# Reordered start of the first chunk: group order, field preparation, kernel-piece schedule, first transposes and whole-pair splitting from pair 4

A Trainium2 kernel in raw Bass, reviewed for correctness before it was run.

## The reference

~~~python
import numpy as np
import jax
import jax.numpy as jnp
def _softmax(x, axis=-1):
    return jax.nn.softmax(x, axis=axis)
def _gelu(x):
    return jax.nn.gelu(x, approximate=True)
def _silu(x):
    return jax.nn.silu(x)
def _sigmoid(x):
    return jax.nn.sigmoid(x)
def _layernorm(x, axis=-1, eps=1e-05):
    m = jnp.mean(x, axis=axis, keepdims=True)
    v = jnp.var(x, axis=axis, keepdims=True)
    return (x - m) / jnp.sqrt(v + eps)
def _scatter_add(tgt, idx, src, axis=0):
    return tgt.at[idx].add(src)
def _segment_sum(src, seg, n):
    return jax.ops.segment_sum(src, seg, n)
kernel_name = 'mk_dlrm_tower_d1_rec_r8_ef8a60'
def setup_inputs(seed: int=0):
    np.random.seed(seed)
    _w = jnp.asarray
    def _rec_inputs():
        import jax
        import jax.numpy as jnp
        _tk = jax.random.key(seed)
        dense_ctx = jax.random.normal(jax.random.fold_in(_tk, 190), (2048, 16), jnp.float32)
        ids = jnp.stack([jax.random.randint(jax.random.fold_in(_tk, 200 + f), (2048,), 0, v, jnp.int32) for f, v in enumerate([125000, 12500, 12500, 1250, 1250, 125000, 12500, 12500, 1000, 125000, 12500, 12500, 1000, 1000, 1250, 12500, 1000, 12500, 1250, 1000, 1000, 1250, 1000, 1250, 1000, 1250, 1000, 1000, 1000, 1250, 1250, 1000])], axis=1)
        tbl_0 = 0.05 * jax.random.normal(jax.random.fold_in(_tk, 500 + 0), (125000, 64), jnp.float32)
        tbl_1 = 0.05 * jax.random.normal(jax.random.fold_in(_tk, 500 + 1), (12500, 64), jnp.float32)
        tbl_2 = 0.05 * jax.random.normal(jax.random.fold_in(_tk, 500 + 2), (12500, 64), jnp.float32)
        tbl_3 = 0.05 * jax.random.normal(jax.random.fold_in(_tk, 500 + 3), (1250, 64), jnp.float32)
        tbl_4 = 0.05 * jax.random.normal(jax.random.fold_in(_tk, 500 + 4), (1250, 64), jnp.float32)
        tbl_5 = 0.05 * jax.random.normal(jax.random.fold_in(_tk, 500 + 5), (125000, 64), jnp.float32)
        tbl_6 = 0.05 * jax.random.normal(jax.random.fold_in(_tk, 500 + 6), (12500, 64), jnp.float32)
        tbl_7 = 0.05 * jax.random.normal(jax.random.fold_in(_tk, 500 + 7), (12500, 64), jnp.float32)
        tbl_8 = 0.05 * jax.random.normal(jax.random.fold_in(_tk, 500 + 8), (1000, 64), jnp.float32)
        tbl_9 = 0.05 * jax.random.normal(jax.random.fold_in(_tk, 500 + 9), (125000, 64), jnp.float32)
        tbl_10 = 0.05 * jax.random.normal(jax.random.fold_in(_tk, 500 + 10), (12500, 64), jnp.float32)
        tbl_11 = 0.05 * jax.random.normal(jax.random.fold_in(_tk, 500 + 11), (12500, 64), jnp.float32)
        tbl_12 = 0.05 * jax.random.normal(jax.random.fold_in(_tk, 500 + 12), (1000, 64), jnp.float32)
        tbl_13 = 0.05 * jax.random.normal(jax.random.fold_in(_tk, 500 + 13), (1000, 64), jnp.float32)
        tbl_14 = 0.05 * jax.random.normal(jax.random.fold_in(_tk, 500 + 14), (1250, 64), jnp.float32)
        tbl_15 = 0.05 * jax.random.normal(jax.random.fold_in(_tk, 500 + 15), (12500, 64), jnp.float32)
        tbl_16 = 0.05 * jax.random.normal(jax.random.fold_in(_tk, 500 + 16), (1000, 64), jnp.float32)
        tbl_17 = 0.05 * jax.random.normal(jax.random.fold_in(_tk, 500 + 17), (12500, 64), jnp.float32)
        tbl_18 = 0.05 * jax.random.normal(jax.random.fold_in(_tk, 500 + 18), (1250, 64), jnp.float32)
        tbl_19 = 0.05 * jax.random.normal(jax.random.fold_in(_tk, 500 + 19), (1000, 64), jnp.float32)
        tbl_20 = 0.05 * jax.random.normal(jax.random.fold_in(_tk, 500 + 20), (1000, 64), jnp.float32)
        tbl_21 = 0.05 * jax.random.normal(jax.random.fold_in(_tk, 500 + 21), (1250, 64), jnp.float32)
        tbl_22 = 0.05 * jax.random.normal(jax.random.fold_in(_tk, 500 + 22), (1000, 64), jnp.float32)
        tbl_23 = 0.05 * jax.random.normal(jax.random.fold_in(_tk, 500 + 23), (1250, 64), jnp.float32)
        tbl_24 = 0.05 * jax.random.normal(jax.random.fold_in(_tk, 500 + 24), (1000, 64), jnp.float32)
        tbl_25 = 0.05 * jax.random.normal(jax.random.fold_in(_tk, 500 + 25), (1250, 64), jnp.float32)
        tbl_26 = 0.05 * jax.random.normal(jax.random.fold_in(_tk, 500 + 26), (1000, 64), jnp.float32)
        tbl_27 = 0.05 * jax.random.normal(jax.random.fold_in(_tk, 500 + 27), (1000, 64), jnp.float32)
        tbl_28 = 0.05 * jax.random.normal(jax.random.fold_in(_tk, 500 + 28), (1000, 64), jnp.float32)
        tbl_29 = 0.05 * jax.random.normal(jax.random.fold_in(_tk, 500 + 29), (1250, 64), jnp.float32)
        tbl_30 = 0.05 * jax.random.normal(jax.random.fold_in(_tk, 500 + 30), (1250, 64), jnp.float32)
        tbl_31 = 0.05 * jax.random.normal(jax.random.fold_in(_tk, 500 + 31), (1000, 64), jnp.float32)
        _rk = jax.random.fold_in(_tk, 7)
        W_top1 = 0.0441942 * jax.random.normal(jax.random.fold_in(_tk, 801), (512, 512), jnp.float32)
        W_top2 = 0.0441942 * jax.random.normal(jax.random.fold_in(_tk, 802), (512, 256), jnp.float32)
        W_top3 = 0.0625 * jax.random.normal(jax.random.fold_in(_tk, 803), (256, 1), jnp.float32)
        b_top1 = jnp.zeros((512,), jnp.float32)
        b_top2 = jnp.zeros((256,), jnp.float32)
        return (dense_ctx, ids, tbl_0, tbl_1, tbl_2, tbl_3, tbl_4, tbl_5, tbl_6, tbl_7, tbl_8, tbl_9, tbl_10, tbl_11, tbl_12, tbl_13, tbl_14, tbl_15, tbl_16, tbl_17, tbl_18, tbl_19, tbl_20, tbl_21, tbl_22, tbl_23, tbl_24, tbl_25, tbl_26, tbl_27, tbl_28, tbl_29, tbl_30, tbl_31, W_top1, b_top1, W_top2, b_top2, W_top3)
    dense_ctx, ids, tbl_0, tbl_1, tbl_2, tbl_3, tbl_4, tbl_5, tbl_6, tbl_7, tbl_8, tbl_9, tbl_10, tbl_11, tbl_12, tbl_13, tbl_14, tbl_15, tbl_16, tbl_17, tbl_18, tbl_19, tbl_20, tbl_21, tbl_22, tbl_23, tbl_24, tbl_25, tbl_26, tbl_27, tbl_28, tbl_29, tbl_30, tbl_31, W_top1, b_top1, W_top2, b_top2, W_top3 = _rec_inputs()
    def _L0_rec_setup():
        import jax, jax.numpy as jnp
        import numpy as np
        B, F, E = (512, 32, 64)
        P = F * (F - 1) // 2
        key = jax.random.key(seed)
        k1, k2 = jax.random.split(key)
        x = jax.random.normal(k1, (B, F, E), dtype=jnp.float32)
        kernel = jax.random.normal(k2, (E, P, E), dtype=jnp.float32) * 0.05
        return {'x': x, 'kernel': kernel}
    _L0_rec_all = _L0_rec_setup()
    _L0_rec_in = {k: v for k, v in _L0_rec_all.items() if k in ('kernel',)}
    del _L0_rec_all
    return {'dense_ctx': dense_ctx, 'ids': ids, 'tbl_0': tbl_0, 'tbl_1': tbl_1, 'tbl_2': tbl_2, 'tbl_3': tbl_3, 'tbl_4': tbl_4, 'tbl_5': tbl_5, 'tbl_6': tbl_6, 'tbl_7': tbl_7, 'tbl_8': tbl_8, 'tbl_9': tbl_9, 'tbl_10': tbl_10, 'tbl_11': tbl_11, 'tbl_12': tbl_12, 'tbl_13': tbl_13, 'tbl_14': tbl_14, 'tbl_15': tbl_15, 'tbl_16': tbl_16, 'tbl_17': tbl_17, 'tbl_18': tbl_18, 'tbl_19': tbl_19, 'tbl_20': tbl_20, 'tbl_21': tbl_21, 'tbl_22': tbl_22, 'tbl_23': tbl_23, 'tbl_24': tbl_24, 'tbl_25': tbl_25, 'tbl_26': tbl_26, 'tbl_27': tbl_27, 'tbl_28': tbl_28, 'tbl_29': tbl_29, 'tbl_30': tbl_30, 'tbl_31': tbl_31, 'W_top1': W_top1, 'b_top1': b_top1, 'W_top2': W_top2, 'b_top2': b_top2, 'W_top3': W_top3, 'L0_rec_kernel': _L0_rec_in['kernel']}
def reference(dense_ctx, ids, tbl_0, tbl_1, tbl_2, tbl_3, tbl_4, tbl_5, tbl_6, tbl_7, tbl_8, tbl_9, tbl_10, tbl_11, tbl_12, tbl_13, tbl_14, tbl_15, tbl_16, tbl_17, tbl_18, tbl_19, tbl_20, tbl_21, tbl_22, tbl_23, tbl_24, tbl_25, tbl_26, tbl_27, tbl_28, tbl_29, tbl_30, tbl_31, W_top1, b_top1, W_top2, b_top2, W_top3, L0_rec_kernel):
    import jax
    import jax.numpy as jnp
    def _L0_rec_ref(x, kernel):
        import jax, jax.numpy as jnp
        import numpy as np
        B, F, E = (512, 32, 64)
        P = F * (F - 1) // 2
        nf = x.shape[1]
        row_idx, col_idx = np.triu_indices(nf, k=1)
        p = x[:, row_idx, :]
        q = x[:, col_idx, :]
        kp = jnp.einsum('bpe,fpe,bpf->bp', p, kernel, q)
        return kp
    e = jnp.stack([tbl_0[ids[:, 0]], tbl_1[ids[:, 1]], tbl_2[ids[:, 2]], tbl_3[ids[:, 3]], tbl_4[ids[:, 4]], tbl_5[ids[:, 5]], tbl_6[ids[:, 6]], tbl_7[ids[:, 7]], tbl_8[ids[:, 8]], tbl_9[ids[:, 9]], tbl_10[ids[:, 10]], tbl_11[ids[:, 11]], tbl_12[ids[:, 12]], tbl_13[ids[:, 13]], tbl_14[ids[:, 14]], tbl_15[ids[:, 15]], tbl_16[ids[:, 16]], tbl_17[ids[:, 17]], tbl_18[ids[:, 18]], tbl_19[ids[:, 19]], tbl_20[ids[:, 20]], tbl_21[ids[:, 21]], tbl_22[ids[:, 22]], tbl_23[ids[:, 23]], tbl_24[ids[:, 24]], tbl_25[ids[:, 25]], tbl_26[ids[:, 26]], tbl_27[ids[:, 27]], tbl_28[ids[:, 28]], tbl_29[ids[:, 29]], tbl_30[ids[:, 30]], tbl_31[ids[:, 31]]], axis=1)
    z = _L0_rec_ref(e, L0_rec_kernel)
    z = z.reshape(z.shape[0], -1)
    h = jnp.concatenate([z, dense_ctx], axis=1)
    h = jnp.maximum(h @ W_top1 + b_top1, 0.0)
    h = jnp.maximum(h @ W_top2 + b_top2, 0.0)
    y = h @ W_top3
    return y
_drawn_inputs = setup_inputs
def setup_inputs(seed=0):
    import zlib
    import numpy as np
    out = dict(_drawn_inputs(seed))
    spreads = {'b_top1': (0.0, 0.1), 'b_top2': (0.0, 0.1)}
    factors = {'tbl_0': 6.413,
     'tbl_1': 5.931,
     'tbl_2': 5.79,
     'tbl_3': 5.841,
     'tbl_4': 4.74,
     'tbl_5': 6.029,
     'tbl_6': 5.631,
     'tbl_7': 5.011,
     'tbl_8': 5.646,
     'tbl_9': 5.807,
     'tbl_10': 5.564,
     'tbl_11': 5.427,
     'tbl_12': 5.258,
     'tbl_13': 5.173,
     'tbl_14': 5.735,
     'tbl_15': 5.652,
     'tbl_16': 5.334,
     'tbl_17': 5.952,
     'tbl_18': 5.013,
     'tbl_19': 5.405,
     'tbl_20': 5.226,
     'tbl_21': 5.622,
     'tbl_22': 5.976,
     'tbl_23': 5.897,
     'tbl_24': 5.938,
     'tbl_25': 5.478,
     'tbl_26': 5.614,
     'tbl_27': 5.534,
     'tbl_28': 5.855,
     'tbl_29': 5.589,
     'tbl_30': 5.66,
     'tbl_31': 6.04}
    for name, (base, spread) in spreads.items():
        noise = np.random.default_rng([zlib.crc32(name.encode()), seed]).standard_normal(out[name].shape)
        drawn = base * np.exp(spread * noise) if base else spread * noise
        out[name] = jnp.asarray(drawn.astype(out[name].dtype))
    for name, factor in factors.items():
        out[name] = (out[name] * factor).astype(out[name].dtype)
    return out
~~~

## The kernel before

This version passed the check below.

~~~python
from contextlib import ExitStack
import concourse.bass as bass
from concourse import mybir
F32 = mybir.dt.float32
F32R = mybir.dt.float32r
I32 = mybir.dt.int32
ALU = mybir.AluOpType
ACT = mybir.ActivationFunctionType
B, F, E = 2048, 32, 64
DENSE, H1, H2 = 16, 512, 256
P = 128
N = 512
CHUNKS = B // N
TILES = N // P
PAIRS = F // 2
AC_SLOT, AD_SLOT = PAIRS, PAIRS + 1
FOURS = F // 4
SLOTS = PAIRS + 2
def group_list():
    special = {m: [(4 * m + 1, AC_SLOT, m), (4 * m + 2, AD_SLOT, m)] for m in range(FOURS)}
    ac, ad = special[0]
    groups = [ac, (2, 2, None), (2, 3, None), ad, (3, 0, None), (3, 2, None), (3, 3, None)]
    ac, ad = special[1]
    groups += [(4, 0, None), (4, 4, None), (5, 0, None), (5, 4, None), ac]
    groups += [ad, (6, 0, None), (6, 4, None), (7, 0, None), (7, 2, None), (7, 4, None)]
    groups += [(j, k, None) for j in (8, 9) for k in (0, 1)]
    for j in range(10, F):
        if j % 4 == 2:
            groups += [(j, k, None) for k in range(2)] + special[j // 4]
            groups += [(j, k, None) for k in range(2, j // 2 - 1)]
        else:
            groups += [(j, k, None) for k in range(j // 2)]
    kept = [(F - 5, k, None) for k in range(PAIRS - 3 - KEPT, PAIRS - 3)]
    groups = [g for g in groups if g not in kept]
    groups.remove(special[FOURS - 1][0])
    at = groups.index((F - 2, 0, None))
    groups[at:at] = [special[FOURS - 1][0]] + kept
    soon = [(F - 1, k, None) for k in range(4)]
    groups = [g for g in groups if g not in soon]
    at = groups.index((F - 2, EARLY_LAST, None))
    return groups[:at] + soon + groups[at:]
KEPT = 8
EARLY_LAST = 5
def slot_of(group):
    return group[1]
def field_pairs(group):
    j, s, m = group
    if m is None:
        return (2 * s, j), (2 * s + 1, j)
    return (4 * m, j), (4 * m + (2 if s == AC_SLOT else 3), j)
GROUPS = group_list()
DUOS = len(GROUPS) // 2
QUADS = len(GROUPS) // 4
DUO = [sorted(GROUPS[2 * d:2 * d + 2], key=slot_of) for d in range(DUOS)]
Z_QUADS = P // 8
Z_BANKS = -(-QUADS // Z_QUADS)
SUM_ROWS = 2 * (QUADS - (Z_BANKS - 1) * Z_QUADS)
PIECE = 1024
PIECE_GROUPS = PIECE // (2 * E)
PIECES = len(GROUPS) // PIECE_GROUPS
STAGES, LATE_STAGES = 4, 2
EARLY = PIECES - STAGES
BORROWED_SLOT = PAIRS - LATE_STAGES * PIECE // N
ROW_RING = 4
HALF_RING = 4
def half_slots():
    slots = {}
    for j in range(1, F):
        if j % 4 >= 2 and j < F - 2:
            slots[j] = j % 4 - 2
        elif j < 20:
            slots[j] = 3 - j % 4
        else:
            slots[j] = 2 + j % 2
    return slots
HALF_SLOT = half_slots()
def predecessor(j):
    here = [i for i in range(1, j) if HALF_SLOT[i] == HALF_SLOT[j]]
    if here:
        return here[-1], 0
    return [i for i in range(1, F) if HALF_SLOT[i] == HALF_SLOT[j]][-1], 1
def stage_of(p):
    if p < EARLY:
        return p % STAGES, p // STAGES + 1
    return STAGES + (p - EARLY) % LATE_STAGES, (p - EARLY) // LATE_STAGES + 1
def duos_where(test):
    return [d for d in range(DUOS) if any(test(g) for g in DUO[d])]
FIRST_MOVING = {j: duos_where(lambda g: g[0] == j)[0] for j in range(1, F)}
LAST_MOVING = {j: duos_where(lambda g: g[0] == j)[-1] for j in range(1, F)}
LAST_READ = {s: duos_where(lambda g: g[1] == s or g[2] == s // 2)[-1] for s in range(PAIRS)}
SPECIAL_DUO = {m: duos_where(lambda g: g[2] == m)[-1] for m in range(FOURS)}
TOGETHER = 6
LENT = (4,)
STEPS = [(2, 3), (1,)] + [(2 * q, 2 * q + 1) for q in range(2, PAIRS)]
RANK = {j: r + 1 for r, j in enumerate(j for step in STEPS for j in step)}
FIRST_USE = {q: duos_where(lambda g: g[0] // 2 == q or (g[1] if g[2] is None else 2 * g[2] + 1) == q)[0]
             for q in range(PAIRS)}
FIRST_DUO = {q: min(FIRST_MOVING[2 * q], FIRST_MOVING[2 * q + 1]) for q in range(2, PAIRS)}
FIRST_DUO[PAIRS - 1] = FIRST_MOVING[F - 2]
def split_schedule():
    at = {}
    for q in range(2, PAIRS):
        free = max([0] + [LAST_MOVING[i] + 1 for i, last_chunk in map(predecessor, (2 * q, 2 * q + 1))
                          if not last_chunk])
        even = free + 1 + (free + 1) % 2
        first = FIRST_DUO[q]
        at[2 * q] = even if even < first else max(min(free, first), min(even, first - 1))
        at[2 * q + 1] = max(at[2 * q], min(at[2 * q] + 2, FIRST_MOVING[2 * q + 1] - 1))
        if q <= 5:
            for j in (2 * q, 2 * q + 1):
                at[j] = max(LAST_MOVING[predecessor(j)[0]] + 1, FIRST_DUO[q] - 3 + j % 2) if q > 2 else 1
    return at
SPLIT_BEFORE = split_schedule()
TURN_BEFORE = {q: FIRST_DUO[q - 3] if q > 5 else q - 4 for q in range(4, PAIRS)}
FIRST_TURN = {q: FIRST_DUO[q - 2] if q in LENT else min(FIRST_USE[q] - 3, SPLIT_BEFORE[2 * q] - 2)
              for q in range(4, PAIRS)}
NEXT_LATE = {LAST_READ[0] + 3: 2, LAST_READ[0] + 4: 3}
FIRST_NEXT_TURN = {FIRST_TURN[PAIRS - 1] + 1: 0, FIRST_TURN[PAIRS - 1] + 2: 1, **NEXT_LATE}
NEXT_TURN = {FIRST_DUO[PAIRS - 3]: 0, FIRST_DUO[PAIRS - 2]: 1, **NEXT_LATE}
NEXT_SPLIT = {LAST_READ[0] + 4: 2, LAST_READ[0] + 6: 3, LAST_MOVING[F - 2] + 3: 1}
STARTING = [8, 14, 20, 20]
SECOND = 22
LAST_PIECES = BORROWED_SLOT - 1
PIECES_BY = {q: min(PIECES, SECOND - (SECOND - PIECES) * (q - 2) // (LAST_PIECES - 2)) for q in range(2, PAIRS)}
def piece_schedule():
    at = {p: (p - STARTING[-1]) // 2 for p in range(STARTING[-1], SECOND)}
    for q in range(3, PAIRS):
        start, end = SPLIT_BEFORE[2 * q - 1] + 2, SPLIT_BEFORE[2 * q + 1] + 2
        pieces = range(PIECES_BY[q - 1], PIECES_BY[q])
        for n, p in enumerate(pieces):
            at[p] = start + n * (end - start) // len(pieces)
    return at
PIECE_BEFORE = piece_schedule()
SPILL_BEFORE = {0: 5, 1: 7, 2: FOURS}
COPY_BEFORE = {kb: DUO[2 * (Z_QUADS * (kb + 1) + 1)][-1][0] // 2 + 2 for kb in range(Z_BANKS - 1)}
def z_rows():
    rows, dense = [], 0
    for kb in range(Z_BANKS):
        for r in range(P):
            column_tile, s, half = r // 32, r % 32 // 2, r % 2
            quad = kb * Z_QUADS + s
            if quad < QUADS:
                group = DUO[2 * quad + column_tile // 2][column_tile % 2]
                rows.append(field_pairs(group)[half])
            else:
                rows.append(dense)
                dense += 1
    return rows
def dlrm_tower(nc, ids, tables, pair_kernel, dense, w1, b1, w2, b2, w3, z_dram, out):
    with ExitStack() as ctx:
        def psum(name, shape):
            return ctx.enter_context(nc.psum_tensor(name, shape, F32))
        def sem(name):
            return ctx.enter_context(nc.semaphore(name))
        place = [-(-nc.sbuf_base // 32) * 32]
        def sb(name, shape, dt, at=place):
            width = 4
            for s in shape[1:]:
                width *= s
            t = nc.alloc_sbuf_tensor_at(name, shape, dt, offset=at[0])
            at[0] += -(-width // 32) * 32
            return t
        kernel_at = place[0]
        freed = [place[0]]
        kernel_sb = sb("kernel_sb", [P, len(GROUPS), 2 * E], F32R)
        staged = [nc.alloc_sbuf_tensor_at(f"staged{i}", [P, PIECE], F32, offset=kernel_at + (EARLY + i) * 4 * PIECE)
                  for i in range(STAGES)]
        multiplier = sb("multiplier", [P, SLOTS, N], F32)
        rows = sb("rows", [P, ROW_RING, TILES, 2, E], F32)
        halves = sb("halves", [P, HALF_RING, 2, N], F32R)
        products = sb("products", [P, 4, 2, N], F32)
        sums = sb("sums", [P, N], F32)
        idx = sb("idx", [P, TILES, F], I32)
        identity = sb("identity", [P, P], F32)
        selector = sb("selector", [P, 62], F32)
        w1_sb = sb("w1_sb", [P, 4, H1], F32, freed)
        w2_sb = sb("w2_sb", [P, 4, H2], F32, freed)
        w3_sb = sb("w3_sb", [P, 2, 32], F32, freed)
        b1_sb = sb("b1_sb", [P, 4], F32, freed)
        b2_sb = sb("b2_sb", [P, 2], F32, freed)
        z_sb = sb("z_sb", [P, CHUNKS, Z_BANKS, N], F32, freed)
        h1_sb = sb("h1_sb", [P, 2, 4, N], F32, freed)
        h2_sb = sb("h2_sb", [P, CHUNKS, 2, N], F32, freed)
        y_sb = sb("y_sb", [P, N], F32, freed)
        freed_duo = -(-(freed[0] - kernel_at) // (4 * 2 * E * 2))
        y_ps = [psum(f"y_ps{i}", [P, 2, N]) for i in range(2)]
        sum_ps = [psum(f"sum_ps{i}", [P, N]) for i in range(2)]
        turned = [psum(f"turned{i}", [P, N]) for i in range(2)]
        ids_landed = sem("ids_landed")
        rows_landed = [sem(f"rows_landed{i}") for i in range(ROW_RING)]
        pool_passed = sem("pool_passed")
        sync_passed = sem("sync_passed")
        identity_cleared = sem("identity_cleared")
        identity_made = sem("identity_made")
        selector_cleared = sem("selector_cleared")
        selector_made = sem("selector_made")
        kernel_landed = [sem(f"kernel_landed{i}") for i in range(STAGES + LATE_STAGES)]
        kernel_high = sem("kernel_high")
        kernel_split = sem("kernel_split")
        pair_turned = sem("pair_turned")
        pair_stored = sem("pair_stored")
        special_stored = sem("special_stored")
        field_high = sem("field_high")
        field_split = sem("field_split")
        field_ready = sem("field_ready")
        field_moved = sem("field_moved")
        duo_ready = sem("duo_ready")
        duo_multiplied = sem("duo_multiplied")
        quad_summed = sem("quad_summed")
        bank_copied = sem("bank_copied")
        bank_spilled = sem("bank_spilled")
        dense_placed = sem("dense_placed")
        weights_landed = sem("weights_landed")
        z_landed = [sem(f"z_landed{c}") for c in range(CHUNKS)]
        h1_ready = sem("h1_ready")
        h1_kept = sem("h1_kept")
        h2_ready = sem("h2_ready")
        h2_kept = sem("h2_kept")
        y_ready = sem("y_ready")
        y_kept = sem("y_kept")
        out_written = sem("out_written")
        SPILLED = (Z_BANKS - 1 + 4) * 16
        def loaded(p, lo, hi):
            stage = stage_of(p)[0]
            if stage < STAGES:
                return staged[stage][lo:hi, :]
            at = BORROWED_SLOT + (stage - STAGES) * PIECE // N
            return multiplier[lo:hi, at:at + PIECE // N, :].rearrange("p s n -> p (s n)")
        def kept(p, lo, hi):
            return kernel_sb[lo:hi, p * PIECE_GROUPS:(p + 1) * PIECE_GROUPS, :].rearrange("p g e -> p (g e)")
        block = ctx.enter_context(nc.Block())
        @block.gpsimd
        def _(pool):
            def make_identity():
                nc.gpsimd.memset(identity[:], 0.0).then_inc(identity_cleared, 1)
                pool.wait_ge(identity_cleared, 1)
                nc.gpsimd.affine_select(out=identity[:], in_=identity[:], compare_op=ALU.not_equal, fill=1.0, base=0,
                                        pattern=[[-1, P]], channel_multiplier=1).then_inc(identity_made, 1)
            def gather(c, first):
                if not first:
                    for s in range(ROW_RING):
                        pool.wait_ge(rows_landed[s], c * (PAIRS // ROW_RING) * 2 * TILES * 16)
                        pool.sem_inc(pool_passed, 1)
                src = ids[:, 0] if first else ids[:, bass.ds(c, 1)].rearrange("p o t f -> p (o t) f")
                pool.dma_start(idx[:], src).then_inc(ids_landed, 16)
                if first:
                    make_identity()
                pool.wait_ge(ids_landed, c * 16 + 16)
                pool.sem_inc(pool_passed, 1)
                for q in range(PAIRS):
                    if not first or q >= ROW_RING:
                        pool.wait_ge(pair_turned, c * PAIRS + (q - ROW_RING + 1))
                        pool.sem_inc(pool_passed, 1)
                    for h in range(2):
                        j = 2 * q + h
                        for t in range(TILES):
                            pool.indirect_dma_start(rows[:, q % ROW_RING, t, h, :], None, tables[j],
                                                    bass.IndirectOffsetOnAxis(ap=idx[:, t, j:j + 1], axis=0)
                                                    ).then_inc(rows_landed[q % ROW_RING], 16)
            gather(0, True)
            with pool.Fori(1, CHUNKS) as c:
                gather(c, False)
        @block.sync
        def _(sp):
            def load(p):
                stage, uses = stage_of(p)
                if uses > 1:
                    sp.wait_ge(kernel_split, p + 1 - (STAGES if p < EARLY else LATE_STAGES))
                for half in range(2):
                    sp.dma_start(loaded(p, half * E, half * E + E), pair_kernel[p]).then_inc(kernel_landed[stage], 16)
            def special(c, m, first):
                sp.wait_ge(pair_stored, c * PAIRS + 2 * m + 2)
                sp.sem_inc(sync_passed, 1)
                if m:
                    sp.wait_ge(duo_multiplied, c * DUOS + SPECIAL_DUO[m - 1] + 1)
                elif not first:
                    sp.wait_ge(duo_multiplied, (c - 1) * DUOS + SPECIAL_DUO[FOURS - 1] + 1)
                low, high = slice(0, E), slice(E, P)
                for slot, source in ((AC_SLOT, low), (AD_SLOT, high)):
                    sp.dma_start(multiplier[low, slot, :], multiplier[low, 2 * m, :]).then_inc(special_stored, 16)
                    sp.dma_start(multiplier[high, slot, :], multiplier[source, 2 * m + 1, :]).then_inc(special_stored, 16)
            def spill(c, kb):
                sp.wait_ge(bank_copied, c * Z_BANKS + kb + 1)
                if kb < Z_BANKS - 1:
                    sp.dma_start(z_dram[kb, :, bass.ds(c * N, N)], sums[:]).then_inc(bank_spilled, 16)
                else:
                    for q in range(4):
                        sp.dma_start(z_dram[kb, q * 32:q * 32 + SUM_ROWS, bass.ds(c * N, N)],
                                     sums[q * 32:q * 32 + SUM_ROWS, :]).then_inc(bank_spilled, 16)
            def chunk(c, first):
                loads = 0
                for m in range(FOURS):
                    if first:
                        for p in range(loads, PIECES_BY[2 * m + 1] if m else STARTING[-1]):
                            load(p)
                            loads = p + 1
                    for kb in range(Z_BANKS - 1):
                        if SPILL_BEFORE[kb] == m:
                            spill(c, kb)
                    special(c, m, first)
                    if m == 3 and not first:
                        spill(c - 1, Z_BANKS - 1)
                spill(c, Z_BANKS - 2)
            chunk(0, True)
            for q in range(4):
                sp.dma_start(z_dram[Z_BANKS - 1, q * 32 + SUM_ROWS:q * 32 + 32, :],
                             dense[q * 4:q * 4 + 4, :]).then_inc(dense_placed, 16)
            with sp.Fori(1, CHUNKS) as c:
                chunk(c, False)
            sp.wait_ge(duo_ready, (CHUNKS - 1) * DUOS + freed_duo)
            for dst, src in ((w1_sb, w1), (w2_sb, w2), (w3_sb, w3), (b1_sb, b1), (b2_sb, b2)):
                sp.dma_start(dst[:], src).then_inc(weights_landed, 16)
            sp.wait_ge(dense_placed, 4 * 16)
            for c in range(CHUNKS):
                if c == CHUNKS - 1:
                    spill(c, Z_BANKS - 1)
                sp.wait_ge(bank_spilled, (c + 1) * SPILLED)
                sp.dma_start(z_sb[:, c], z_dram[:, :, c * N:c * N + N].rearrange("k p n -> p k n")).then_inc(z_landed[c], 16)
            sp.wait_ge(y_kept, 1)
            sp.dma_start(out.rearrange("o (c n) -> (o c) n", n=N), y_sb[0:P:32, :]).then_inc(out_written, 16)
            sp.wait_ge(out_written, 16)
        @block.tensor
        def _(pe):
            def turn(c, q, first):
                pe.wait_ge(rows_landed[q % ROW_RING], (c * (PAIRS // ROW_RING) + q // ROW_RING + 1) * 2 * TILES * 16)
                if q >= 2 or not first:
                    pe.wait_ge(pair_stored, c * PAIRS + q - 1)
                for t in range(TILES):
                    last = nc.tensor.transpose(turned[q % 2][:, t * P:(t + 1) * P],
                                               rows[:, q % ROW_RING, t].rearrange("p h e -> p (h e)"), identity[:])
                last.then_inc(pair_turned, 1)
            def bilinear(c, d, first):
                if not first or d >= 2:
                    pe.wait_ge(duo_multiplied, c * DUOS + d - 1)
                for bank, group in enumerate(DUO[d]):
                    for half in range(2):
                        last = nc.tensor.matmul(y_ps[d % 2][:, bank, :], kernel_sb[:, GROUPS.index(group), :],
                                                halves[:, HALF_SLOT[group[0]], half, :],
                                                start=(half == 0), stop=(half == 1))
                last.then_inc(duo_ready, 1)
            def add_up(c, quad, first):
                pe.wait_ge(duo_multiplied, c * DUOS + 2 * quad + 2)
                kb, s = quad // Z_QUADS, quad % Z_QUADS
                if s == 0 and not (first and kb < 2):
                    pe.wait_ge(bank_copied, c * Z_BANKS + kb - 1)
                for q in range(4):
                    last = nc.tensor.matmul(sum_ps[kb % 2][32 * q:32 * q + 32, :], selector[:, 30 - 2 * s:62 - 2 * s],
                                            products[:, (2 * quad + q // 2) % 4, q % 2, :],
                                            start=(s == 0), stop=(s == Z_QUADS - 1 or quad == QUADS - 1))
                last.then_inc(quad_summed, 1)
            def chunk(c, first):
                if first:
                    pe.wait_ge(identity_made, 1)
                    for q in range(4):
                        turn(c, q, first)
                pieces, fields = 0, 0
                for d in range(DUOS):
                    if d in FIRST_NEXT_TURN and first:
                        turn(c + 1, FIRST_NEXT_TURN[d], False)
                    elif d in NEXT_TURN and not first:
                        with pe.If(c < CHUNKS - 1):
                            turn(c + 1, NEXT_TURN[d], False)
                    for q, before in (FIRST_TURN if first else TURN_BEFORE).items():
                        if before == d:
                            turn(c, q, first)
                    if max(RANK[g[0]] for g in DUO[d]) > fields:
                        fields = max(RANK[g[0]] for g in DUO[d])
                        pe.wait_ge(field_ready, c * (F - 1) + fields)
                    if first and d * 2 // PIECE_GROUPS + 1 > pieces:
                        pieces = d * 2 // PIECE_GROUPS + 1
                        pe.wait_ge(kernel_split, pieces)
                    bilinear(c, d, first)
                    if d % 2 and d > 2:
                        add_up(c, d // 2 - 1, first)
                    elif d == 0 and not first:
                        add_up(c - 1, QUADS - 1, False)
            chunk(0, True)
            with pe.Fori(1, CHUNKS) as c:
                chunk(c, False)
            add_up(CHUNKS - 1, QUADS - 1, False)
            def layer1(c):
                pe.wait_ge(z_landed[c], 16)
                for n in range(4):
                    if c:
                        pe.wait_ge(h1_kept, (c - 1) * 4 + n + 1)
                    else:
                        pe.wait_ge(duo_multiplied, CHUNKS * DUOS)
                    for kb in range(4):
                        last = nc.tensor.matmul(y_ps[n // 2][:, n % 2, :], w1_sb[:, kb, n * P:n * P + P],
                                                z_sb[:, c, kb, :], start=(kb == 0), stop=(kb == 3))
                    last.then_inc(h1_ready, 1)
            def layer2(c):
                pe.wait_ge(h1_kept, 4 * c + 4)
                for n in range(2):
                    if c:
                        pe.wait_ge(h2_kept, (c - 1) * 2 + n + 1)
                    else:
                        pe.wait_ge(bank_copied, CHUNKS * Z_BANKS)
                    for kb in range(4):
                        last = nc.tensor.matmul(sum_ps[n][:], w2_sb[:, kb, n * P:n * P + P], h1_sb[:, c % 2, kb, :],
                                                start=(kb == 0), stop=(kb == 3))
                    last.then_inc(h2_ready, 1)
            def layer3():
                pe.wait_ge(h2_kept, 2 * CHUNKS)
                for kb in range(2):
                    for c in range(CHUNKS):
                        last = nc.tensor.matmul(turned[0][32 * c:32 * c + 32, :], w3_sb[:, kb, :], h2_sb[:, c, kb, :],
                                                start=(kb == 0), stop=(kb == 1))
                last.then_inc(y_ready, 1)
            pe.wait_ge(weights_landed, 5 * 16)
            for step in range(CHUNKS + 1):
                if step < CHUNKS:
                    layer1(step)
                if step >= 1:
                    layer2(step - 1)
            layer3()
        @block.scalar
        def _(act):
            def kernel_piece_high(p):
                stage, uses = stage_of(p)
                act.wait_ge(kernel_landed[stage], uses * 32)
                if p >= EARLY:
                    act.wait_ge(kernel_split, EARLY)
                nc.scalar.activation(kept(p, 0, P), loaded(p, 0, P), ACT.Copy).then_inc(kernel_high, 1)
            def copy(dst, src):
                return nc.scalar.activation(dst, src, ACT.Copy)
            def half(h):
                return slice(h * E, h * E + E)
            def store(c, q, first):
                act.wait_ge(pair_turned, c * PAIRS + q + 1)
                if not first:
                    act.wait_ge(duo_multiplied, (c - 1) * DUOS + LAST_READ[q] + 1)
                elif q == BORROWED_SLOT:
                    act.wait_ge(kernel_split, PIECES)
                copy(multiplier[:, q, :], turned[q % 2][:]).then_inc(pair_stored, 1)
            def prepare(c, fields, first):
                own = {j: half(j % 2) for j in fields}
                other = {j: half(1 - j % 2) for j in fields}
                for j in fields:
                    before, last_chunk = predecessor(j)
                    if not last_chunk:
                        act.wait_ge(duo_ready, c * DUOS + LAST_MOVING[before] + 1)
                    elif not first:
                        act.wait_ge(duo_ready, (c - 1) * DUOS + LAST_MOVING[before] + 1)
                    act.wait_ge(pair_stored, c * PAIRS + j // 2 + 1)
                    copy(halves[own[j], HALF_SLOT[j], 0, :], multiplier[own[j], j // 2, :]).then_inc(field_high, 1)
                for j in fields:
                    act.wait_ge(field_high, c * (F - 1) + RANK[j])
                    copy(halves[other[j], HALF_SLOT[j], 0, :], halves[own[j], HALF_SLOT[j], 0, :].bitcast(F32))
                    act.wait_ge(field_split, c * (F - 1) + RANK[j])
                    copy(halves[other[j], HALF_SLOT[j], 1, :],
                         halves[own[j], HALF_SLOT[j], 1, :].bitcast(F32)).then_inc(field_ready, 1)
            def prepare_pair(c, q, first):
                (e, o), (low, high) = (HALF_SLOT[2 * q], HALF_SLOT[2 * q + 1]), (half(0), half(1))
                act.wait_ge(duo_ready, c * DUOS + LAST_MOVING[predecessor(2 * q)[0]] + 1)
                act.wait_ge(pair_stored, c * PAIRS + q + 1)
                copy(halves[:, e, 0, :], multiplier[:, q, :]).then_inc(field_high, 2)
                act.wait_ge(duo_ready, c * DUOS + LAST_MOVING[predecessor(2 * q + 1)[0]] + 1)
                act.wait_ge(field_high, c * (F - 1) + RANK[2 * q + 1])
                for n in range(2):
                    if n == 1:
                        act.wait_ge(field_split, c * (F - 1) + RANK[2 * q + 1])
                    copy(halves[high, o, n, :], halves[high, e, n, :].bitcast(F32))
                    copy(halves[low, o, n, :], halves[high, e, n, :].bitcast(F32)).then_inc(field_moved, 1)
                act.wait_ge(field_moved, (c * (PAIRS - TOGETHER) + q - TOGETHER + 1) * 2)
                for n in range(2):
                    last = copy(halves[high, e, n, :], halves[low, e, n, :].bitcast(F32))
                last.then_inc(field_ready, 2)
            def copy_bank(c, kb, first):
                act.wait_ge(quad_summed, c * QUADS + min(Z_QUADS * (kb + 1), QUADS))
                if not first or kb:
                    act.wait_ge(bank_spilled, c * SPILLED + kb * 16)
                nc.scalar.activation(sums[:], sum_ps[kb % 2][:], ACT.Copy).then_inc(bank_copied, 1)
            def chunk(c, first):
                def starting(q):
                    if first:
                        for p in range(STARTING[q - 1] if q else 0, STARTING[q]):
                            kernel_piece_high(p)
                    store(c, q, first)
                starting(0)
                starting(1)
                prepare(c, (2, 3), first)
                starting(2)
                starting(3)
                prepare(c, (1,), first)
                if first:
                    for p in range(STARTING[-1], SECOND):
                        kernel_piece_high(p)
                for q in range(2, PAIRS):
                    for kb in range(Z_BANKS - 1):
                        if COPY_BEFORE[kb] == q:
                            copy_bank(c, kb, first)
                    if first and q + 1 in LENT:
                        store(c, q + 1, first)
                    if q < TOGETHER:
                        prepare(c, (2 * q, 2 * q + 1), first)
                    else:
                        prepare_pair(c, q, first)
                    if first and q + 1 < PAIRS:
                        for p in range(PIECES_BY[q], PIECES_BY[q + 1]):
                            kernel_piece_high(p)
                    if not first and q + 2 < PAIRS:
                        store(c, q + 2, first)
                    if first and 3 < q + 1 < PAIRS and q + 1 not in LENT:
                        store(c, q + 1, first)
                    if q == 4 and not first:
                        copy_bank(c - 1, Z_BANKS - 1, False)
                for kb in range(Z_BANKS - 1):
                    if COPY_BEFORE[kb] >= PAIRS:
                        copy_bank(c, kb, first)
            chunk(0, True)
            with act.Fori(1, CHUNKS) as c:
                chunk(c, False)
            copy_bank(CHUNKS - 1, Z_BANKS - 1, False)
            def keep1(c):
                if c >= 2:
                    act.wait_ge(h2_ready, 2 * (c - 1))
                for n in range(4):
                    act.wait_ge(h1_ready, 4 * c + n + 1)
                    nc.scalar.activation(h1_sb[:, c % 2, n, :], y_ps[n // 2][:, n % 2, :], ACT.Relu,
                                         bias=b1_sb[:, n:n + 1]).then_inc(h1_kept, 1)
            def keep2(c):
                for n in range(2):
                    act.wait_ge(h2_ready, 2 * c + n + 1)
                    nc.scalar.activation(h2_sb[:, c, n, :], sum_ps[n][:], ACT.Relu,
                                         bias=b2_sb[:, n:n + 1]).then_inc(h2_kept, 1)
            act.wait_ge(weights_landed, 5 * 16)
            for step in range(CHUNKS + 1):
                if step < CHUNKS:
                    keep1(step)
                if step >= 1:
                    keep2(step - 1)
        @block.vector
        def _(dve):
            nc.vector.memset(selector[:], 0.0).then_inc(selector_cleared, 1)
            dve.wait_ge(selector_cleared, 1)
            nc.vector.memset(selector[0:E, 30:31], 1.0).then_inc(selector_made, 1)
            nc.vector.memset(selector[E:P, 31:32], 1.0).then_inc(selector_made, 1)
            def kernel_piece_low(p):
                dve.wait_ge(kernel_high, p + 1)
                nc.vector.tensor_tensor(kept(p, E, P), loaded(p, E, P), kept(p, E, P).bitcast(F32),
                                        ALU.subtract).then_inc(kernel_split, 1)
            def split(c, j):
                if j // 2 >= TOGETHER:
                    dve.wait_ge(field_high, c * (F - 1) + RANK[j + 1])
                    at = slice(0, P)
                else:
                    dve.wait_ge(field_high, c * (F - 1) + RANK[j])
                    at = slice(j % 2 * E, j % 2 * E + E)
                nc.vector.tensor_tensor(halves[at, HALF_SLOT[j], 1, :], multiplier[at, j // 2, :],
                                        halves[at, HALF_SLOT[j], 0, :].bitcast(F32), ALU.subtract).then_inc(field_split, 2 if j // 2 >= TOGETHER else 1)
            def multiply(c, d, first):
                if not first or d >= 4:
                    dve.wait_ge(quad_summed, c * QUADS + d // 2 - 1)
                dve.wait_ge(duo_ready, c * DUOS + d + 1)
                s0, s1 = (slot_of(g) for g in DUO[d])
                if s0 == s1:
                    for bank in range(2):
                        last = nc.vector.tensor_tensor(products[:, d % 4, bank, :], y_ps[d % 2][:, bank, :],
                                                       multiplier[:, s0, :], ALU.mult)
                else:
                    last = nc.vector.tensor_tensor(products[:, d % 4], y_ps[d % 2][:],
                                                   multiplier[:, s0:s1 + 1:s1 - s0, :], ALU.mult)
                last.then_inc(duo_multiplied, 1)
            def chunk(c, first):
                if first:
                    for p in range(STARTING[-1]):
                        if p == STARTING[1]:
                            split(c, 2)
                            split(c, 3)
                        kernel_piece_low(p)
                    split(c, 1)
                pairs, fours = 0, 0
                for d in range(DUOS):
                    if d in NEXT_SPLIT and first:
                        split(c + 1, NEXT_SPLIT[d])
                    elif d in NEXT_SPLIT:
                        with dve.If(c < CHUNKS - 1):
                            split(c + 1, NEXT_SPLIT[d])
                    for j in range(4, F):
                        if SPLIT_BEFORE[j] == d and (j < 2 * TOGETHER or j % 2 == 0):
                            split(c, j)
                    for p in range(STARTING[-1], PIECES):
                        if first and PIECE_BEFORE[p] == d:
                            kernel_piece_low(p)
                    for _, s, m in DUO[d]:
                        if m is None and s + 1 > pairs:
                            pairs = s + 1
                            dve.wait_ge(pair_stored, c * PAIRS + pairs)
                        elif m is not None and m + 1 > fours:
                            fours = m + 1
                            dve.wait_ge(special_stored, (c * FOURS + fours) * 64)
                    multiply(c, d, first)
            chunk(0, True)
            with dve.Fori(1, CHUNKS) as c:
                chunk(c, False)
            dve.wait_ge(y_ready, 1)
            nc.vector.tensor_copy(y_sb[:], turned[0][:]).then_inc(y_kept, 1)
def kernel(**inputs):
    import numpy as np
    import concourse.bacc as bacc
    from concourse.bass_utils import run_bass_kernel_spmd
    pair_number = {}
    for i in range(F):
        for j in range(i + 1, F):
            pair_number[i, j] = len(pair_number)
    ids = np.ascontiguousarray(np.asarray(inputs["ids"]).reshape(CHUNKS, TILES, P, F).transpose(2, 0, 1, 3))
    by_pair = np.asarray(inputs["L0_rec_kernel"]).transpose(1, 0, 2)
    k = np.stack([by_pair[pair_number[i, j]] if i < j else by_pair[pair_number[j, i]].T
                  for g in GROUPS for i, j in field_pairs(g)], axis=1).reshape(E, PIECES, PIECE)
    pair_kernel = np.ascontiguousarray(k.transpose(1, 0, 2))
    pairs = len(pair_number)
    w1_rows = [pair_number[min(r), max(r)] if isinstance(r, tuple) else pairs + r for r in z_rows()]
    w1 = np.ascontiguousarray(np.asarray(inputs["W_top1"])[w1_rows].reshape(4, P, H1).transpose(1, 0, 2))
    w2 = np.ascontiguousarray(np.asarray(inputs["W_top2"]).reshape(4, P, H2).transpose(1, 0, 2))
    w3 = np.ascontiguousarray(np.broadcast_to(np.asarray(inputs["W_top3"]).reshape(2, P).T[:, :, None], (P, 2, 32)))
    b1 = np.ascontiguousarray(np.asarray(inputs["b_top1"]).reshape(4, P).T)
    b2 = np.ascontiguousarray(np.asarray(inputs["b_top2"]).reshape(2, P).T)
    dense = np.ascontiguousarray(np.asarray(inputs["dense_ctx"]).T)
    arrays = {"ids": ids, "pair_kernel": pair_kernel, "dense": dense, "w1": w1, "b1": b1, "w2": w2, "b2": b2, "w3": w3}
    for f in range(F):
        arrays[f"tbl_{f}"] = np.ascontiguousarray(inputs[f"tbl_{f}"])
    nc = bacc.Bacc("TRN2", target_bir_lowering=False, num_devices=1)
    ap = {n: nc.dram_tensor(n + "_dram", a.shape, mybir.dt.from_np(a.dtype), kind="ExternalInput").ap()
          for n, a in arrays.items()}
    z_dram = nc.dram_tensor("z_dram", (Z_BANKS, P, B), F32, kind="Internal").ap()
    out = nc.dram_tensor("out_dram", (1, B), F32, kind="ExternalOutput").ap()
    dlrm_tower(nc, ap["ids"], [ap[f"tbl_{f}"] for f in range(F)], ap["pair_kernel"], ap["dense"], ap["w1"], ap["b1"],
               ap["w2"], ap["b2"], ap["w3"], z_dram, out)
    r = run_bass_kernel_spmd(nc, [{n + "_dram": a for n, a in arrays.items()}], core_ids=[0])
    return r.results[0]["out_dram"].reshape(B, 1)
~~~

## The change

The change shortens the start-up of the first chunk. The first duo now needs only the two special groups of fields 0 to 3. The first multiplications can therefore begin after 14 kernel pieces instead of 20, and the transposes of pairs 2 and 3 move in between the first duos. Pieces 14 to 21 are split three per duo while multiplication is already running, and field 1 is prepared before the later pieces. Whole-pair preparation (`TOGETHER`) now starts at pair 4, which saves Vector instructions.

~~~diff
--- before.py
+++ after.py
@@ -18,9 +18,9 @@
 SLOTS = PAIRS + 2
 def group_list():
     special = {m: [(4 * m + 1, AC_SLOT, m), (4 * m + 2, AD_SLOT, m)] for m in range(FOURS)}
     ac, ad = special[0]
-    groups = [ac, (2, 2, None), (2, 3, None), ad, (3, 0, None), (3, 2, None), (3, 3, None)]
+    groups = [ac, ad, (3, 0, None), (2, 2, None), (2, 3, None), (3, 2, None), (3, 3, None)]
     ac, ad = special[1]
     groups += [(4, 0, None), (4, 4, None), (5, 0, None), (5, 4, None), ac]
     groups += [ad, (6, 0, None), (6, 4, None), (7, 0, None), (7, 2, None), (7, 4, None)]
     groups += [(j, k, None) for j in (8, 9) for k in (0, 1)]
@@ -88,9 +88,9 @@
 FIRST_MOVING = {j: duos_where(lambda g: g[0] == j)[0] for j in range(1, F)}
 LAST_MOVING = {j: duos_where(lambda g: g[0] == j)[-1] for j in range(1, F)}
 LAST_READ = {s: duos_where(lambda g: g[1] == s or g[2] == s // 2)[-1] for s in range(PAIRS)}
 SPECIAL_DUO = {m: duos_where(lambda g: g[2] == m)[-1] for m in range(FOURS)}
-TOGETHER = 6
+TOGETHER = 4
 LENT = (4,)
 STEPS = [(2, 3), (1,)] + [(2 * q, 2 * q + 1) for q in range(2, PAIRS)]
 RANK = {j: r + 1 for r, j in enumerate(j for step in STEPS for j in step)}
 FIRST_USE = {q: duos_where(lambda g: g[0] // 2 == q or (g[1] if g[2] is None else 2 * g[2] + 1) == q)[0]
@@ -111,9 +111,9 @@
                 at[j] = max(LAST_MOVING[predecessor(j)[0]] + 1, FIRST_DUO[q] - 3 + j % 2) if q > 2 else 1
     return at
 SPLIT_BEFORE = split_schedule()
 TURN_BEFORE = {q: FIRST_DUO[q - 3] if q > 5 else q - 4 for q in range(4, PAIRS)}
-FIRST_TURN = {q: FIRST_DUO[q - 2] if q in LENT else min(FIRST_USE[q] - 3, SPLIT_BEFORE[2 * q] - 2)
+FIRST_TURN = {2: 1, 3: 2} | {q: FIRST_DUO[q - 2] if q in LENT else min(FIRST_USE[q] - 3, SPLIT_BEFORE[2 * q] - 2)
               for q in range(4, PAIRS)}
 NEXT_LATE = {LAST_READ[0] + 3: 2, LAST_READ[0] + 4: 3}
 FIRST_NEXT_TURN = {FIRST_TURN[PAIRS - 1] + 1: 0, FIRST_TURN[PAIRS - 1] + 2: 1, **NEXT_LATE}
 NEXT_TURN = {FIRST_DUO[PAIRS - 3]: 0, FIRST_DUO[PAIRS - 2]: 1, **NEXT_LATE}
@@ -122,9 +122,9 @@
 SECOND = 22
 LAST_PIECES = BORROWED_SLOT - 1
 PIECES_BY = {q: min(PIECES, SECOND - (SECOND - PIECES) * (q - 2) // (LAST_PIECES - 2)) for q in range(2, PAIRS)}
 def piece_schedule():
-    at = {p: (p - STARTING[-1]) // 2 for p in range(STARTING[-1], SECOND)}
+    at = {p: (p - STARTING[1]) // 3 for p in range(STARTING[1], SECOND)}
     for q in range(3, PAIRS):
         start, end = SPLIT_BEFORE[2 * q - 1] + 2, SPLIT_BEFORE[2 * q + 1] + 2
         pieces = range(PIECES_BY[q - 1], PIECES_BY[q])
         for n, p in enumerate(pieces):
@@ -290,9 +290,9 @@
             def chunk(c, first):
                 loads = 0
                 for m in range(FOURS):
                     if first:
-                        for p in range(loads, PIECES_BY[2 * m + 1] if m else STARTING[-1]):
+                        for p in range(loads, PIECES_BY[2 * m + 1] if m else STARTING[1] + 2):
                             load(p)
                             loads = p + 1
                     for kb in range(Z_BANKS - 1):
                         if SPILL_BEFORE[kb] == m:
@@ -350,10 +350,10 @@
                 last.then_inc(quad_summed, 1)
             def chunk(c, first):
                 if first:
                     pe.wait_ge(identity_made, 1)
-                    for q in range(4):
-                        turn(c, q, first)
+                    turn(c, 0, first)
+                    turn(c, 1, first)
                 pieces, fields = 0, 0
                 for d in range(DUOS):
                     if d in FIRST_NEXT_TURN and first:
                         turn(c + 1, FIRST_NEXT_TURN[d], False)
@@ -479,11 +479,14 @@
                     store(c, q, first)
                 starting(0)
                 starting(1)
                 prepare(c, (2, 3), first)
+                if first:
+                    prepare(c, (1,), first)
                 starting(2)
                 starting(3)
-                prepare(c, (1,), first)
+                if not first:
+                    prepare(c, (1,), first)
                 if first:
                     for p in range(STARTING[-1], SECOND):
                         kernel_piece_high(p)
                 for q in range(2, PAIRS):
@@ -563,14 +566,12 @@
                                                    multiplier[:, s0:s1 + 1:s1 - s0, :], ALU.mult)
                 last.then_inc(duo_multiplied, 1)
             def chunk(c, first):
                 if first:
-                    for p in range(STARTING[-1]):
-                        if p == STARTING[1]:
-                            split(c, 2)
-                            split(c, 3)
+                    for p in range(STARTING[1]):
                         kernel_piece_low(p)
-                    split(c, 1)
+                    for j in (2, 3, 1):
+                        split(c, j)
                 pairs, fours = 0, 0
                 for d in range(DUOS):
                     if d in NEXT_SPLIT and first:
                         split(c + 1, NEXT_SPLIT[d])
@@ -579,9 +580,9 @@
                             split(c + 1, NEXT_SPLIT[d])
                     for j in range(4, F):
                         if SPLIT_BEFORE[j] == d and (j < 2 * TOGETHER or j % 2 == 0):
                             split(c, j)
-                    for p in range(STARTING[-1], PIECES):
+                    for p in range(STARTING[1], PIECES):
                         if first and PIECE_BEFORE[p] == d:
                             kernel_piece_low(p)
                     for _, s, m in DUO[d]:
                         if m is None and s + 1 > pairs:
~~~

## The check

The check is the build for the chip, then a run in the instruction-level simulator with its race detector on. The run must end, and the outputs must be finite and agree with the reference within bounds. The ways it can end:

A. it passes
B. a data race: two accesses to the same memory (SBUF, PSUM or DRAM) that nothing orders, a PSUM bank conflict among them
C. a semaphore race: a wait that different increments can meet, or an increment or clear that is not ordered with a wait and can change what the wait sees
D. deadlock or hang: instructions wait on each other for ever, whether the build finds the cycle, the simulator stops, or the run times out
E. NaN or inf turns up in an output or on the way
F. wrong values: finite, but they differ from the reference by more than the check allows
G. a read of memory that was never written or still holds another tile's data, or an access out of bounds
H. the build refuses the kernel: no space, an operand or instruction that the hardware rules do not allow, or a check of the builder such as low-precision accumulation
I. the chip stops the program with an error

## The review, before the run

**Duos after the reorder.** D0 = (1,16,0),(2,17,0). D1 = (3,0),(2,2). D2 = (3,2),(2,3). D3 = (4,0),(3,3). From D4 on nothing changes. Slots are distinct and ascending, so `multiplier[:, s0:s1 + 1:s1 - s0, :]` stays legal. `pair_kernel` and `w1_rows` derive from `GROUPS`, so layouts follow the new order.

**Field semaphores at the start.** `RANK` is 2→1, 3→2, 1→3, 4→4. Scalar prepares 2, 3, 1 and Vector splits `for j in (2, 3, 1)`, so `field_high`, `field_split` and `field_ready` all reach 3. D0 waits `field_ready` ≥ 3. Safe.

**Transposes.** `turn(2)` at d=1 needs `pair_stored` ≥ 1 and `turn(3)` at d=2 needs ≥ 2. Both come before any `bilinear` that needs Vector beyond D0, so Scalar's `store(2)` and `store(3)` can proceed. Safe.

**Special slots.** Sync loads pieces 0..15; load 15 needs `kernel_split` ≥ 12, and 14 arrive unconditionally. It then runs `special(0)` on `pair_stored` ≥ 2. D0 waits `special_stored` ≥ 64. Safe.

**`TOGETHER = 4`.**
- Pairs 4 and 5 now use `prepare_pair`. It raises `field_high` and `field_ready` by 2, and `split` raises `field_split` by 2.
- The `field_moved` target, `(c * (PAIRS - TOGETHER) + q - TOGETHER + 1) * 2`, follows the constant.
- Splits fall at d=6 and d=8. The predecessors' last duos are 4 and 5, then 7 and 8, so the `duo_ready` waits can be met. Safe.

**Kernel pieces in the first chunk (least trust).** Four staging buffers carry the early pieces. `load(p)` waits `sp.wait_ge(kernel_split, p + 1 - (STAGES if p < EARLY else LATE_STAGES))`, which is p − 3.

Vector's order is now:
- pieces 0..13, then splits 2, 3, 1;
- d=0: pieces 14, 15, 16 (`(p - STARTING[1]) // 3` = 0), then multiply D0, with `kernel_split` = 17;
- d=1: the loop over `SPLIT_BEFORE[j] == d` runs before the loop over `PIECE_BEFORE[p] == d`. `SPLIT_BEFORE[4]` and `SPLIT_BEFORE[5]` are both 1 (the `if q > 2 else 1` branch). So `split(0, 4)` and `split(0, 5)` come ahead of pieces 17, 18, 19.

`split(0, 4)` waits `field_high` ≥ 4. The fourth increment comes from Scalar's `prepare(c, (4, 5))` at q=2. Scalar's order before it is pieces 14..19, `store(2)`, `store(3)`, then `for p in range(STARTING[-1], SECOND)`, which is pieces 20 and 21.

- Pieces 18 and 19 need `kernel_split` 15 and 16; d=0 supplies both.
- Piece 20 needs 17; d=0 supplies exactly that.
- Piece 21 needs `load(21)`, which waits `kernel_split` ≥ 18. The eighteenth increment is Vector's `kernel_piece_low(17)`, queued behind `split(0, 4)`.

The cycle is closed:
- Vector at `split(0, 4)` waits for Scalar's `field_high` = 4.
- Scalar at `kernel_piece_high(21)` waits for Sync's load 21.
- Sync at `load(21)` waits for `kernel_split` = 18, stuck at 17.
- That increment belongs to Vector behind its split.

Tensor then stops at `bilinear(0, 3)`, which needs two duos multiplied and has one. No other instruction raises these semaphores. The stop does not depend on timing. The Trainium skill's "Debugging Trainium Hangs" page lists such an unsatisfiable set of semaphore waits as a first cause of a hang.

The previous version had pieces 0..19 low before d=0 and 20, 21 at d=0, so `load(21)` was free before `split(0, 4)`.

**Anything earlier?**
- `turned[0]` is rewritten only after `pair_stored` ≥ 1.
- Staging reuse is guarded by `kernel_split`.
- `kernel_landed` has one load outstanding per stage.
- The `halves` slots of fields 1, 2 and 3 have no earlier reader in chunk 0.
- No race, NaN source or illegal operand appears before the stop.

Chances: A 3%, B 2%, C 1%, D 91%, E 0%, F 1%, G 1%, H 1%, I 0%.

Forecast: D

## The result

The version deadlocked.

~~~text
DeadlockException: Deadlock detected!
simulate(): machine quiescent with 12 timeline(s) still parked — deadlock:
  core 0 I-1038: parked on SemWait { wait: SyncWait { sync_type: semaphore, id: 118, ant_name: Some("kernel_split"), wait_mode: sem_ge_imm, wait_value: Some(18), wait_reg: None }, receive_overhead_ns: 0 }
  core 0 I-1350: parked on SemWait { wait: SyncWait { sync_type: semaphore, id: 124, ant_name: Some("field_ready"), wait_mode: sem_ge_imm, wait_value: Some(4), wait_reg: None }, receive_overhead_ns: 12 }
  core 0 I-309: parked on SemWait { wait: SyncWait { sync_type: semaphore, id: 119, ant_name: Some("pair_turned"), wait_mode: sem_ge_imm, wait_value: Some(6), wait_reg: None }, receive_overhead_ns: 8 }
  core 0 I-4137: parked on SemWait { wait: SyncWait { sync_type: semaphore, id: 112, ant_name: Some("kernel_landed1"), wait_mode: sem_ge_imm, wait_value: Some(192), wait_reg: None }, receive_overhead_ns: 8 }
  core 0 I-4139: parked on DeviceAcquire { device: Engine { engine: Activation, component: WAIT_STAGE }, role: OTHER, parts: DeviceParts { mask: 65535, mode: 0 } }
  core 0 I-4141: parked on DeviceAcquire { device: Engine { engine: Activation, component: WAIT_STAGE }, role: OTHER, parts: DeviceParts { mask: 65535, mode: 0 } }
  core 0 I-4980: parked on SemWait { wait: SyncWait { sync_type: semaphore, id: 122, ant_name: Some("field_high"), wait_mode: sem_ge_imm, wait_value: Some(4), wait_reg: None }, receive_overhead_ns: 7 }
  core 0 I-4982: parked on DeviceAcquire { device: Engine { engine: DVE, component: WAIT_STAGE }, role: OTHER, parts: DeviceParts { mask: 65535, mode: 0 } }
  core 0 I-4984: parked on DeviceAcquire { device: Engine { engine: DVE, component: WAIT_STAGE }, role: OTHER, parts: DeviceParts { mask: 65535, mode: 0 } }
  core 0 I-4986: parked on DeviceAcquire { device: Engine { engine: DVE, component: WAIT_STAGE }, role: OTHER, parts: DeviceParts { mask: 65535, mode: 0 } }
  core 0 I-4988: parked on DeviceAcquire { device: Engine { engine: DVE, component: WAIT_STAGE }, role: OTHER, parts: DeviceParts { mask: 65535, mode: 0 } }
  core 0 I-4991: parked on DeviceAcquire { device: Engine { engine: DVE, component: WAIT_STAGE }, role: OTHER, parts: DeviceParts { mask: 65535, mode: 0 } }
  Core 0: ACT waits for SP, SP waits for DVE, DVE waits for ACT.
  The program has branches, so an instruction said to be still to come may never run.
[cut]
~~~

## The repair

A later version passed the same check. Against the failing version:

~~~diff
--- before.py
+++ after.py
@@ -123,7 +123,7 @@
 LAST_PIECES = BORROWED_SLOT - 1
 PIECES_BY = {q: min(PIECES, SECOND - (SECOND - PIECES) * (q - 2) // (LAST_PIECES - 2)) for q in range(2, PAIRS)}
 def piece_schedule():
-    at = {p: (p - STARTING[1]) // 3 for p in range(STARTING[1], SECOND)}
+    at = {p: min((p - STARTING[1]) // 4, 1) for p in range(STARTING[1], SECOND)}
     for q in range(3, PAIRS):
         start, end = SPLIT_BEFORE[2 * q - 1] + 2, SPLIT_BEFORE[2 * q + 1] + 2
         pieces = range(PIECES_BY[q - 1], PIECES_BY[q])
@@ -578,12 +578,12 @@
                     elif d in NEXT_SPLIT:
                         with dve.If(c < CHUNKS - 1):
                             split(c + 1, NEXT_SPLIT[d])
+                    for p in range(STARTING[1], PIECES):
+                        if first and PIECE_BEFORE[p] == d:
+                            kernel_piece_low(p)
                     for j in range(4, F):
                         if SPLIT_BEFORE[j] == d and (j < 2 * TOGETHER or j % 2 == 0):
                             split(c, j)
-                    for p in range(STARTING[1], PIECES):
-                        if first and PIECE_BEFORE[p] == d:
-                            kernel_piece_low(p)
                     for _, s, m in DUO[d]:
                         if m is None and s + 1 > pairs:
                             pairs = s + 1
~~~

## Which parts matter

Each of these was run through the same check:

- only the part of the repair at lines 126 to 126 (from `at = {p: (p - STARTING[1]) // 3 for p in range(STARTING[1], SECOND)}`) of the failing version: passed the check
- only the part of the repair at lines 581 to 581 (from `for j in range(4, F):`) of the failing version: failed with a data race ("RaceCondition: Single-core race (core 0) / READ(staged2_52) without proper synchronization with prior op WRITE(staged2_52) that updates kernel_landed2 to 160, but this READ only waited on kernel_landed2 >= 128. The prior op is SDMA packets on HWDGE queue of SP (qSPDynamicHW) engines 0,1,2,3,4,5,6,7,8,9,10,11,12,13,14,15 (#41 on engine 0). / Prior Instruction I-1030 :  SP DMACopy out=[dt.float32@staged2_52_set+65536:[[1024, 64], [1, 1024]]] in=[dt.float32@pair_kernel_dram_set+1179648:[[1024, 64], [1, 1024]]] queue=qSPDynamicHW mode=Copy oob_is_err=True cc")
- only the part of the repair at lines 584 to 586 (from `for p in range(STARTING[1], PIECES):`) of the failing version: deadlocked, as before

## Why

The fault is an order on Vector. The piece whose split frees a staging buffer now stands behind a field split, and that field split needs Scalar to get past the load that wants the buffer. Two parts of the code make it together: `at = {p: (p - STARTING[1]) // 3 for p in range(STARTING[1], SECOND)}`, and the d-loop order that puts the `SPLIT_BEFORE[j] == d` loop ahead of the `PIECE_BEFORE[p] == d` loop.

Code order on each engine, first chunk:

- **Vector:** pieces 0..13 and splits 2, 3, 1. At d=0 come pieces 14, 15, 16 and duo 0, so `kernel_split` is 17. At d=1 comes `split(0, 4)`, because `SPLIT_BEFORE[4]` is 1. Pieces 17, 18, 19 come after it.
- **Scalar:** pieces 14..19, `store(2)`, `store(3)`, pieces 20 and 21, and only then `prepare(c, (4, 5))`, which raises `field_high` to 4.
- **Sync:** load 20, then load 21. Load 21 waits for `kernel_split` ≥ 21 + 1 − 4 = 18.

The messages match:

- I-1038 on `kernel_split` 18 is Sync before load 21.
- I-4137 on `kernel_landed1` 192 is Scalar before piece 21, which is stage 1, sixth use, 6 × 32.
- I-4980 on `field_high` 4 is Vector at `split(0, 4)`.

So Vector waits for a Scalar increment that lies after piece 21. Scalar waits for load 21. Sync waits for an eighteenth `kernel_split`, and the code for it stands after Vector's split. The tool prints the same ring: "ACT waits for SP, SP waits for DVE, DVE waits for ACT."

The rest follows from it. `field_ready` ≥ 4 fits Tensor before duo 3, whose field 4 has rank 4. `pair_turned` ≥ 6 fits GpSimd before it refills ring buffers for pair 9, after transposes 0..4.

**What cures it.** Line 126 alone passed. With `// 4`, pieces 14..17 run at d=0, so `kernel_split` is 18 before `split(0, 4)`. Load 21 is released and Scalar reaches field 4. This is a cure: the increment now precedes the wait in code order. There is no slack, since 18 is needed and 18 is given. The `min(..., 1)` changes nothing here, because (21 − 14) // 4 is already 1.

**The loop move.** It is not needed for the check, since line 126 passed without it. Its two halves were also run apart, and each half alone is a different program:

- Insertion alone leaves both piece loops, so each piece from 14 on is subtracted twice. The reported write has source offset 1179648 = 18 × 65536, which is load 18, and 160 = 5 × 32. Load 18 is released by `kernel_split` ≥ 15, which the first run of piece 14 supplies. A second run of piece 14 then reads the same buffer, known landed only to 4 × 32 = 128. That race comes from the doubled loop.
- Deletion alone leaves no kernel-piece split on Vector after piece 13. By the code `kernel_split` stays at 14, and it deadlocked. Its message is not printed.

Both halves together without line 126 were not run. By the code, pieces 17, 18, 19 would then stand before `split(0, 4)`, raising `kernel_split` to 20 and opening this ring. Whether anything later would stop is not settled.

The new group order, `TOGETHER = 4`, the moved transposes, the earlier preparation of field 1 and Sync's `STARTING[1] + 2` all remain in the passing versions and need no repair.

## On a chip

By the code a chip would stop too, because the three waits depend only on instruction order and counts, not on timing. The Trainium skill's "Debugging Trainium Hangs" page names unsatisfiable semaphore waits as a cause of kernel hangs, which end in an execution timeout; no chip run is shown.

## The review in hindsight

The forecast and the ring were right. The deciding step was laying out the two loops of Vector's d=1 iteration in code order, counting `kernel_split` to 17 there, and setting that against `load(21)`, which needs 18.

One detail was wrong. The review wrote that "Tensor then stops at `bilinear(0, 3)`, which needs two duos multiplied and has one". The tool shows a wait on `field_ready` ≥ 4. In the d-loop, `pe.wait_ge(field_ready, c * (F - 1) + fields)` stands before `bilinear(c, d, first)`, and duo 3 contains (4, 0), of rank 4. Tensor therefore stops one wait earlier. This does not touch the ring, because Tensor is a bystander.

The line "`kernel_landed` has one load outstanding per stage" held for this version. It rests on each piece being split once, which the run with only the inserted loop breaks.

## What to carry to other kernels

When work that frees a staging buffer is moved later on one engine, list each engine's instructions in code order. Count the freeing semaphore just before every cross-engine wait, because a freeing step placed one instruction after such a wait can close a ring through the loader. Here one extra piece at d=0 (18 instead of 17) separated a deadlock from a pass. A loop move must be judged with its insertion and deletion together: insertion alone processed pieces twice and raced, and deletion alone deadlocked.
